# A change to a kernel

A Trainium2 kernel in raw Bass. Each change is traced through the code before it is run; then its result is given, and at the end why.

## The inputs

From the reference program:

~~~python
kernel_name = 'mk_xattn_ffn_d4_seqx_r8_7108c0'
~~~

The reference program's inputs, by name, type and shape:

~~~text
x: float32 [4, 512, 128]
ctx_1024: float32 [4, 77, 128]
mask_BxS2_bk0: bool [4, 77]
L0_xattn_Wq: float32 [128, 1024]
L0_xattn_Wk: float32 [128, 1024]
L0_xattn_Wv: float32 [128, 1024]
L0_xattn_Wo: float32 [1024, 128]
L0_xattn_bo: float32 [128]
L0_ffn_norm_weight: float32 [128]
L0_ffn_gate_weight: bfloat16 [8, 128]
L0_ffn_gate_bias: bfloat16 [8]
L0_ffn_mlp1_weight: bfloat16 [8, 256, 128]
L0_ffn_mlp1_bias: bfloat16 [8, 256]
L0_ffn_mlp2_weight: bfloat16 [8, 128, 128]
L0_ffn_mlp2_bias: bfloat16 [8, 128]
L1_xattn_wq_w: float32 [128, 128]
L1_xattn_wq_b: float32 [128]
L1_xattn_wk_w: float32 [128, 128]
L1_xattn_wk_b: float32 [128]
L1_xattn_wv_w: float32 [128, 128]
L1_xattn_wv_b: float32 [128]
L1_xattn_dense_w: float32 [128, 128]
L1_xattn_dense_b: float32 [128]
L1_ffn_Wr: float32 [128, 8]
L1_ffn_W1: float32 [8, 128, 512]
L1_ffn_W2: float32 [8, 512, 128]
L2_xattn_W: float32 [128, 256]
L2_xattn_b: float32 [128]
L2_ffn_W1: float32 [8, 128, 512]
L2_ffn_b1: float32 [8, 512]
L2_ffn_W2: float32 [8, 512, 128]
L2_ffn_b2: float32 [8, 128]
L3_xattn_W: float32 [128, 128]
L3_xattn_b: float32 [128]
L3_ffn_gate_w: float32 [8, 128]
L3_ffn_w1: float32 [8, 128, 128]
L3_ffn_w2: float32 [8, 128, 128]
L3_ffn_w3: float32 [8, 128, 128]
L3_ffn_w1s: float32 [1, 128, 128]
L3_ffn_w2s: float32 [1, 128, 128]
L3_ffn_w3s: float32 [1, 128, 128]
~~~

## The kernel

This version passes the check below. Parts that the changes do not touch are left out, as marked.

~~~python
# ... lines 1 to 3 stand in the diff
from contextlib import ExitStack
F32 = mybir.dt.float32
BF16 = mybir.dt.bfloat16
U8 = mybir.dt.uint8
I32 = mybir.dt.int32
ALU = mybir.AluOpType
ACT = mybir.ActivationFunctionType
AXX = mybir.AxisListType.X
P = 128
B, SEQ, D = 4, 512, 128
G, J = B, SEQ // P
T = G * J
M = 77
H = 16
DH0, DH1 = 64, D // H
HM = H * M
NK = -(-HM // P)
CH = [min(P, HM - P * k) for k in range(NK)]
HEADS = [(0, 5), (5, 10), (10, 16)]
E = 8
F = 512
FC = F // P
# ... lines 26 to 31 stand in the diff
NBLK = (T * P + E * (P - 1)) // P
NU = G + E * G
C3 = 3 * E
STAGES = ["a0", "f0", "a1", "f1", "a2", "f2", "a3", "f3"]
HEADED = ["a0", "a1"]
SIGNALS = {k: [(s, G) for s in STAGES] for k in ("st", "ln")}
SIGNALS |= {k: [(s, G) for s in STAGES if s != "f2"] for k in ("xt", "xte")}
SIGNALS |= {"ve": [(s, 1) for s in STAGES], "rstd": [(s, G) for s in STAGES]}
SIGNALS |= {"nv": [(s, 2) for s in STAGES]}
# ... lines 41 to 44 left out
SIGNALS |= {"mx": [(s, 3 * T) for s in HEADED], "exp": [("a0", T), ("a1", T), ("a3", G)],
# ... lines 46 to 64 left out
def later(n):
    return not isinstance(n, int) or n > 0
class Steps:
    def __init__(self, eng, sem, base=0):
        self.eng, self.sem, self.base, self.n = eng, sem, base, 0
# ... lines 70 to 73 left out
def build(nc, A, out):
    ctx = ExitStack()
    with ctx:
# ... lines 77 to 79 left out
        def sem(name):
            stage, _, signal = name.partition("_")
            if stage in STAGES and signal in SIGNALS:
                name = signal
            if name not in sems:
                sems[name] = ctx.enter_context(nc.semaphore(name))
            return sems[name]
        def at(name, n):
            stage, _, signal = name.partition("_")
            base = 1 if name in FROM_ONE or (stage in STAGES and signal in FROM_ONE) else 0
            for s, count in SIGNALS.get(signal, ()) if stage in STAGES else ():
                if s == stage:
                    return sem(name), n + base
                base += count
            assert stage not in STAGES or signal not in SIGNALS, name
            return sem(name), n + base
        def wait_for(eng, name, n):
            if not isinstance(n, int) or n > 0:
                eng.wait_ge(*at(name, n))
        X = sb("X", [P, T, D])
        xn = sb("xn", [P, T, D])
        xnT = sb("xnT", [P, G, SEQ])
# ... lines 102 to 107 left out
        ident = sb("ident", [P, P])
# ... lines 109 to 112 left out
        prT = sb("prT", [P, 2, NK * P])
# ... lines 114 to 133 left out
        vT = prT[:, :, :].rearrange("p a n -> p (a n)")[:, 0:8 * B * M].rearrange("p (c n) -> p c n", c=8)
        vstage = R2[0:M, 0:B * H * D].rearrange("p (b h n) -> p b h n", b=B, h=H)
        prbf = prb[:, :, :].rearrange("p a n -> p (a n)")
        kvT1 = prbf[:, 0:2 * B * M].rearrange("p (a n) -> p a n", a=2)
        vblk = prbf[:, 640:640 + 2 * HM].rearrange("p (a n) -> p a n", a=2)
        w3r = prbf[:, 3712:4096].rearrange("p (a n) -> p a n", a=3)
        zero = R1[:, B * HM:B * HM + F]
        csB = prbf[:, 3200:3200 + B * P].rearrange("p (b n) -> p b n", b=B)
        CT = prbf[0:C3, 0:T * P // 2].bitcast(BF16)
        Csp = prbf[:, 1024:1024 + T * C3 // 2].bitcast(BF16).rearrange("p (t c) -> p t c", t=T)
        hid = prbf[:, 2048:2048 + 4 * SEQ].rearrange("p (a n) -> p a n", a=4)
        sig = xn[:, :, :].rearrange("p t d -> p (t d)").rearrange("p (a n) -> p a n", a=4)
        mlpg = prT[:, 0, 0:2 * SEQ].rearrange("p (a n) -> p a n", a=2)
        mlpl = prT[:, 1, 0:2 * SEQ].rearrange("p (a n) -> p a n", a=2)
        srt1 = R2[:, 3456:3456 + T * D].rearrange("p (k n) -> p k n", k=T)
        res1 = R2[:, 5504:5504 + T * D].rearrange("p (k n) -> p k n", k=T)
        srt2 = R3[:, 0:NBLK * D].rearrange("p (k n) -> p k n", k=NBLK)
        res2 = R3[:, NBLK * D:2 * NBLK * D].rearrange("p (k n) -> p k n", k=NBLK)
        srtT = prbf[:, 0:NBLK * P]
        hid1 = prbf[:, 2048:2048 + 2 * FC * 256].rearrange("p (a c n) -> p a c n", a=2, c=FC)
        hid2 = prbf[:, NBLK * P:NBLK * P + 2 * FC * P].rearrange("p (a c n) -> p a c n", a=2, c=FC)
        back = prbf[:, 0:T * D].rearrange("p (t n) -> p t n", t=T)
        p3 = prbf[:, 2048:2048 + G * J * M].rearrange("p (g j m) -> p g j m", g=G, j=J)
        que2 = grpque[:, :, :, :].rearrange("p a j n -> p a (j n)")
# ... lines 158 to 167 left out
        m2T = sb("m2T", [P, E, P])
        wsel1 = m1T[:, :, :].rearrange("p a n -> p (a n)").bitcast(F32).rearrange("p (a n) -> p a n", a=2)
        wsel2 = m2T[:, :, :].rearrange("p (a c) n -> p a c n", a=2)
        b2pair = R2[:, 7552:7552 + E * D].rearrange("p (e n) -> p e n", e=E)
        m1br = sb("m1br", [E, 2 * P], BF16)
        m1bT = sb("m1bT", [P, 2, E])
# ... lines 174 to 188 left out
        pad = sb("pad", [P, 1])
# ... lines 190 to 221 left out
        accb = sb("accb", [P, J, D], BF16)
# ... lines 223 to 231 left out
        bank = [ctx.enter_context(nc.psum_tensor(f"bank{i}", [P, 512], F32)) for i in range(8)]
        def b4(i):
            return bank[i][:, :].rearrange("p (j n) -> p j n", j=4)
        def bb(i):
            return bank[i][:, :].bitcast(BF16).rearrange("p (j n) -> p j n", j=8)
# ... lines 237 to 250 left out
        def _(sp):
# ... lines 252 to 289 left out
            for b in range(B):
                sp.wait_ge(*at("prep_ev", J_VW + 4 * (b + 1)))
# ... lines 292 to 317 left out
            def sorted_rows(name, n_it, rows, srt, res, outs, per):
# ... lines 319 to 325 left out
                with sp.Fori(0, n_it) as k:
# ... lines 327 to 332 left out
            with sp.Fori(0, G) as g:
# ... lines 334 to 338 left out
        def _(pool):
# ... lines 340 to 342 left out
            c(pool.memset(ident[:, :], 0.0))
            c(pool.memset(zero[:, :], 0.0))
            c(pool.affine_select(out=ident[:, :], in_=ident[:, :], compare_op=ALU.not_equal, fill=1.0,
                                 base=0, pattern=[[-1, P]], channel_multiplier=1))
            c(pool.tensor_copy(identb[:, :], ident[:, :]))
# ... lines 348 to 360 left out
            c(pool.tensor_scalar(thr[:, :], kio[:, 0:T], float(P), None, ALU.mult))
# ... lines 362 to 376 left out
            def attention(name, bias):
                def scale(g, j):
                    t = J * g + j
                    pool.wait_ge(*at(name + "_rs", t + 1))
                    pool.tensor_tensor(prb[:, j, :].rearrange("p (h m) -> p h m", h=H),
                                       prb[:, j, :].rearrange("p (h m) -> p h m", h=H),
                                       rs[:, j % 2, :].unsqueeze(2).to_broadcast([P, H, M]),
                                       ALU.mult).then_inc(sem(name + "_p"), 1)
                def group(g, first):
                    pool.wait_ge(*at(name + "_ln", G))
                    pool.tensor_tensor(X4(g), X4(g), boB[:, bias, :].unsqueeze(1).to_broadcast([P, J, D]),
                                       ALU.add).then_inc(sem(name + "_xb"), 1)
                    for j in range(J):
                        if not (first and j == 0):
                            scale(*((g, j - 1) if j else (g - 1, J - 1)))
                group(0, True)
                with pool.Fori(1, G) as g:
# ... lines 394 to 396 left out
                    "p (j d) -> p j d", j=J)
            pow_rstd("a0")
            pool.wait_ge(*at("ld_later", 112))
            c(pool.tensor_copy(maskf[:, :, :].rearrange("p b m -> p (b m)"), maskw[:, :].bitcast(U8)))
            assert c.n == NCONST
            pool.wait_ge(*at("ld_bo", 48))
            attention("a0", 0)
            pow_rstd("f0")
            for g in range(G):
                pool.wait_ge(*at("f0_ms", g + 1))
                pool.tensor_tensor(gs[:, 1, J * g:J * (g + 1)], gs[:, 0, J * g:J * (g + 1)],
                                   nhalf[:, J * g:J * (g + 1)], ALU.pow).then_inc(sem("f0_rms"), 1)
            with pool.Fori(0, G) as g:
                for e in range(E):
# ... lines 411 to 418 stand in the diff
                pool.wait_ge(*at(name + "_idx", 1))
                pool.wait_ge(*at("zeroed", 16 * NZERO))
                for t in range(T):
                    pool.indirect_dma_start(out=rows, out_offset=bass.IndirectOffsetOnAxis(ap=idx[:, 0, t:t + 1], axis=0),
                                            in_=xn[:, t, :], in_offset=None).then_inc(sem(name + "_put"), 16)
            def collect(name, n, outs):
                pool.wait_ge(*at(name + "_yst", 16 * n))
                for t in range(T):
                    pool.indirect_dma_start(out=back[:, t, :], out_offset=None, in_=outs,
# ... lines 428 to 447 left out
            def first2(k, a):
                e = pool.value_load(tabi[0:1, k, a:a + 1], min_val=0, max_val=E - 1)
                if later(k):
                    pool.wait_ge(*at("f2_up", 2 * k + a - 1))
                pool.tensor_tensor(wsel1[:, a, :], w1_l2[:, e, :], one_bc, ALU.mult).then_inc(sem("f2_w1"), 1)
# ... lines 453 to 456 left out
            with pool.Fori(1, NBLK) as k:
# ... lines 458 to 463 left out
        def _(pe):
            job = [0]
            def begin(n):
                assert n == job[0]
                if n >= 8:
                    pe.wait_ge(*at("prep_ev", n - 7))
# ... lines 470 to 478 left out
            for b in range(B):
                i = pe.transpose(bank[k][:, b * M:(b + 1) * M], ctxr[:, b, :], ident[0:M, 0:M])
            end(i)
            pe.wait_ge(*at("ld_wq", 16))
            for a in range(2):
                k = begin(J_WQ + a)
                for c in range(4):
                    i = pe.transpose(b4(k)[:, c, :], wq[:, (4 * a + c) * P:(4 * a + c + 1) * P], ident[:, :])
                end(i)
            pe.wait_ge(*at("ld_wk", 16))
            pe.wait_ge(*at("prep_ev", J_CTX + 1))
# ... lines 490 to 492 left out
            for h in range(H):
                k = begin(J_A + h)
                o = DH0 * (h % 2)
                pe.wait_ge(*at("prep_ev", J_K + h // 2 + 1))
# ... lines 497 to 499 left out
            for a in range(4):
                i = pe.transpose(b4(k)[:, a, :], w4r[:, a, :], ident[:, :])
# ... lines 502 to 506 left out
            for a, jn in ((1, J_K1), (2, J_V1)):
                k = begin(jn)
                if a == 1:
                    pe.wait_ge(*at("prep_ev", J_W4 + 1))
                end(mm(bank[k][:, 0:B * M], w4T[:, a, :], ctxT[:, :]))
            pe.wait_ge(*at("ld_wo", 16))
            pe.wait_ge(*at("prep_ev", J_V + 8))
            for b in range(B):
                for q in range(4):
                    k = begin(J_VW + 4 * b + q)
                    for a, h in enumerate(HORD[4 * q:4 * q + 4]):
                        o = DH0 * (h % 2)
                        i = mm(b4(k)[0:M, a, :], vT[o:o + DH0, h // 2, b * M:(b + 1) * M], wo[o:o + DH0, h // 2, :])
                    end(i)
            for b in range(B):
                pe.wait_ge(*at("vblk", b + 1))
                for q in range(3):
                    k = begin(J_VB + 3 * b + q)
                    for kk in range(4 * q, min(4 * q + 4, NK)):
                        i = mm(b4(k)[0:CH[kk], kk % 4, :], vblk[:, b % 2, kk * P:kk * P + CH[kk]], w4T[:, 3, :])
# ... lines 527 to 529 left out
            for a in range(3):
                i = pe.transpose(b4(k)[:, a, :], w3r[:, a, :], ident[:, :])
# ... lines 532 to 534 left out
            pe.transpose(bank[k][:, 0:E], gw3r[:, :], ident[0:E, 0:E])
            end(pe.transpose(bank[k][:, E:E + E * FC], b1r[:, :], ident[0:E * FC, 0:E * FC]))
            pe.wait_ge(*at("ld_m", 32))
            for a in range(2):
                k = begin(J_M1 + a)
                for c in range(8):
                    n = 8 * a + c
                    i = pe.transpose(bb(k)[:, c, :], m1r[:, n // 2, (n % 2) * P:(n % 2 + 1) * P], identb[:, :])
                end(i)
            k = begin(J_M2)
            for c in range(E):
                i = pe.transpose(bb(k)[:, c, :], m2r[:, c, :], identb[:, :])
            end(i)
            k = begin(J_SMB)
            pe.transpose(bb(k)[:, 0, 0:E], gw0r[:, :], identb[0:E, 0:E])
            for a in range(2):
                i = pe.transpose(bb(k)[:, 0, E * (a + 1):E * (a + 2)], m1br[:, a:2 * P:2], identb[0:E, 0:E])
# ... lines 552 to 554 left out
            pe.wait_ge(*at("prep_ev", J_W3 + 1))
            for b in range(B):
                i = mm(b4(k)[:, b, :], csB[:, b, :], w3T[:, 1, :])
# ... lines 558 to 560 left out
            pe.wait_ge(*at("prep_ev", J_END))
            pe.wait_ge(*at("consts", NCONST))
            def turn(name):
                for g in range(G):
# ... lines 565 to 567 left out
                    for j in range(J):
                        i = pe.transpose(b4(6 + g % 2)[:, j, :], xn[:, J * g + j, :], ident[:, :])
                    i.then_inc(sem(name + "_xt"), 1)
            def attention(name, keys, vals, q_first):
                src = queT if q_first else grpT
                def scores(g, j, first):
                    t = J * g + j
                    for q, (h0, h1) in enumerate(HEADS):
                        if not (first and j == 0):
# ... lines 577 to 579 left out
                def turned(g, j, first, last=False):
                    t = J * g + j
                    pe.wait_ge(*(at(name + "_last", 1) if last else at(name + "_p", t + 1)))
                    for q in range(3):
                        if not first:
                            pe.wait_ge(*at(name + "_pte", 4 * t - 3 + (q if q < 2 else 3)))
                        for k in range(4 * q, min(4 * q + 4, NK)):
                            i = pe.transpose(b4(3 + q)[0:CH[k], k % 4, :], prb[:, j, k * P:k * P + CH[k]], ident[:, :])
                        i.then_inc(sem(name + "_pt"), 1)
                def values(g, j, first):
                    t = J * g + j
                    if not first:
# ... lines 592 to 594 left out
                    for k in range(NK):
                        if k in (0, 4, 8, 9):
                            pe.wait_ge(*at(name + "_pte", 4 * t + {0: 1, 4: 2, 8: 3, 9: 4}[k]))
                        i = mm(bank[6][:, 0:D], prT[0:CH[k], j % 2, k * P:(k + 1) * P],
                               vals[0:CH[k], g, k, :], k == 0, k == NK - 1)
                    i.then_inc(sem(name + "_out"), 1)
                def group(g, first):
# ... lines 602 to 604 left out
                    for j in range(J):
                        before = (g, 0, first) if j == J - 1 else None if first else (g - 1, j + 1, False)
# ... lines 607 to 610 left out
                        scores(g, j, first)
# ... lines 612 to 616 left out
                with pe.Fori(1, G) as g:
# ... lines 618 to 626 left out
            for g in range(G):
# ... lines 628 to 630 left out
                for j in range(J):
                    i = pe.transpose(bb(6 + g % 2)[:, j, :], nrm[:, J * g + j, :], identb[:, :])
# ... lines 633 to 639 left out
            def weight_rows(name):
                pe.wait_ge(*at(name + "_cs", 1))
                for a in range(2):
                    for t in range(8):
                        i = pe.transpose(bb(4 + a)[0:C3, t, :], Csp[:, 8 * a + t, :], identb[:, :])
                    i.then_inc(sem(name + "_ct"), 1)
                pe.wait_ge(*at(name + "_cte", 2))
            def spread(k, g, e):
                return mm(bank[k][:, :], sel[:, e, :], CT.rearrange("p (g n) -> p g n", g=G)[:, g, :])
# ... lines 649 to 655 stand in the diff
            def f0_down(g, e):
                if e == 0:
                    wait_for(pe, "f0_ob", g)
                pe.wait_ge(*at("f0_act", E * g + e + 1))
                for j in range(J):
                    i = mm(b4(6)[:, j, :], hid[:, e % 4, j * P:(j + 1) * P], m2T[:, e, :], e == 0 and j == 0,
                           e == E - 1 and j == J - 1)
                i.then_inc(sem("f0_dn"), 1)
                if e == 0:
                    for j in range(J):
                        mm(b4(6)[:, j, :], CT.rearrange("p (t n) -> p t n", t=T)[:, J * g + j, :], m2row[:, :],
# ... lines 667 to 669 left out
            def f0_group(g, first):
                for e in range(E):
                    f0_up(g, e)
                    if e >= 3:
                        f0_down(g, e - 3)
                    elif not first:
# ... lines 676 to 678 left out
                    elif not first:
                        f0_spread(g - 1, E - 1)
            f0_group(0, True)
            with pe.Fori(1, G) as g:
# ... lines 683 to 687 left out
            pe.wait_ge(*at("f0_x", G))
# ... lines 689 to 697 left out
            def turn_rows(name, srt, n):
                for g in range(0, n, 4):
# ... lines 700 to 702 left out
                    for k in range(g, min(g + 4, n)):
                        i = pe.transpose(b4(6 + g // 4 % 2)[:, k - g, :], srt[:, k, :], ident[:, :])
                    i.then_inc(sem(name + "_bt"), 1)
            def experts1():
                def up(i, a):
                    pe.wait_ge(*at("f1_w1", 2 * i + a + 1))
                    for q in range(2):
                        if later(i):
# ... lines 711 to 716 left out
                def down(i, a, last=False):
                    pe.wait_ge(*at("f1_w2", 2 * i + a + 1))
                    pe.wait_ge(*at("f1_h", 4 * i + 2 * a + 2))
                    if later(i):
                        pe.wait_ge(*at("f1_y", 2 * i + a - 1))
                    for r in range(2):
                        for c in range(FC):
                            x = mm(b4(4 + a)[:, r, :], hid1[:, a, c, r * P:(r + 1) * P], wsel2[:, a, c, :],
# ... lines 725 to 729 left out
                with pe.Fori(1, E // 2) as i:
# ... lines 731 to 735 left out
            def experts2():
                def up(k, a):
                    pe.wait_ge(*at("f2_w1", 2 * k + a + 1))
                    if later(k):
                        pe.wait_ge(*at("f2_h", 2 * k + a - 1))
                    for c in range(FC):
                        r = mm(b4(a)[:, c, :], wsel1[:, a, c * P:(c + 1) * P],
                               srtT[:, :].rearrange("p (k n) -> p k n", n=P)[:, k, :])
                    r.then_inc(sem("f2_up"), 1)
                def down(k, a):
                    pe.wait_ge(*at("f2_w2", 2 * k + a + 1))
                    pe.wait_ge(*at("f2_h", 2 * k + a + 1))
                    if later(k):
# ... lines 749 to 755 left out
                with pe.Fori(1, NBLK) as k:
# ... lines 757 to 773 left out
            for g in range(G):
                pe.wait_ge(*at("a2_xte", g + 1))
                for j in range(J):
                    i = mm(b4(g)[:, j, :], xnT[:, g, j * P:(j + 1) * P], w3T[:, 0, :])
# ... lines 778 to 800 left out
            def a3_turned(g):
# ... lines 802 to 804 left out
                for j in range(J):
                    i = pe.transpose(b4(6 + g % 2)[0:M, j, :], p3[:, g, j, :], ident[:, :])
                i.then_inc(sem("a3_pt"), 1)
            def a3_values(g):
# ... lines 809 to 811 left out
                for j in range(J):
                    i = mm(b4(g % 2)[:, j, :], prT[0:M, g % 2, j * P:(j + 1) * P], ctxr[:, g, :])
# ... lines 814 to 831 left out
            def f3_up(n, s, e, g):
                if e < E:
                    pe.wait_ge(*at("f3_sx", n - G + 1))
                    src = mlpl[:, s, :]
# ... lines 836 to 841 left out
            def f3_down(n, s, e, g):
# ... lines 843 to 845 left out
                for j in range(J):
                    i = mm(b4(6)[:, j, :], hid[:, s, j * P:(j + 1) * P], w2_l3[:, e, :], e in (0, E) and j == 0,
# ... lines 848 to 860 left out
            def f3_group(g, first, last):
                n = G + E * g
                for e in range(E):
# ... lines 864 to 870 left out
                    elif not first:
                        f3_down(n - 1, (E - 1) % 2, E - 1, g - 1)
            f3_group(0, True, False)
            with pe.Fori(1, G - 1) as g:
# ... lines 875 to 878 left out
        def _(act):
# ... lines 880 to 885 left out
            def ev(o, i, scale=1.0, inc=True):
                x = act.activation(o, i, ACT.Copy, scale=scale)
                if inc:
                    x.then_inc(sem("prep_ev"), 1)
            k = ready(J_CTX)
            ev(ctxT[:, :], bank[k][:, 0:B * M])
            for a in range(2):
                k = ready(J_WQ + a)
                ev(wqT[:, 4 * a:4 * a + 4, :], b4(k))
            for c in range(8):
                k = ready(J_K + c)
                ev(kT[:, c, :], bank[k][:, 0:B * M])
            for h in range(H):
                k = ready(J_A + h)
                ev(keys0[:, :, h * M:(h + 1) * M], bank[k][:, 0:B * M].rearrange("p (b m) -> p b m", b=B), DH0 ** -0.5)
            k = ready(J_W4)
            ev(w4T[:, :, :], b4(k))
            for c in range(8):
                k = ready(J_V + c)
                ev(vT[:, c, :], bank[k][:, 0:B * M])
            act.wait_ge(*at("ld_cols", 64))
            k = ready(J_K1)
            act.activation(kvT1[:, 0, :], bank[k][:, 0:B * M], ACT.Identity, bias=cols[:, 1:2]
                           ).then_inc(sem("prep_ev"), 1)
            k = ready(J_V1)
            act.activation(kvT1[:, 1, :], bank[k][:, 0:B * M], ACT.Identity, bias=cols[:, 2:3]
                           ).then_inc(sem("prep_ev"), 1)
            for b in range(B):
                for q in range(4):
                    k = ready(J_VW + 4 * b + q)
                    r = HORD[4 * q]
                    ev(vstage[:, b, r:r + 7:2, :], b4(k)[0:M, :, :])
            act.wait_ge(*at("vw_out", 16 * B))
            for b in range(B):
                for q in range(3):
                    k = ready(J_VB + 3 * b + q)
                    if q < 2:
                        ev(vals1[:, b, 4 * q:4 * q + 4, :], b4(k))
                    else:
                        ev(vals1[:, b, 8, :], b4(k)[:, 0, :], inc=False)
                        ev(vals1[0:CH[9], b, 9, :], b4(k)[0:CH[9], 1, :])
            k = ready(J_W3)
            ev(w3T[:, :, :], b4(k)[:, 0:3, :])
            k = ready(J_SM)
            ev(gw3T[:, :], bank[k][:, 0:E], inc=False)
            ev(b1T[:, :], bank[k][:, E:E + E * FC])
            for a in range(2):
# ... lines 933 to 942 stand in the diff
            act.activation(ypT[:, :], bank[k][:, 0:B * M], ACT.Relu, bias=cols[:, 3:4]).then_inc(sem("prep_ev"), 1)
            act.wait_ge(*at("prep_ev", J_END))
            def turned(name):
                for g in range(G):
                    act.wait_ge(*at(name + "_xt", g + 1))
                    act.activation(xnT[:, g, :], bank[6 + g % 2][:, :], ACT.Copy).then_inc(sem(name + "_xte"), 1)
            def group_buffer(name, g, used, n):
                act.wait_ge(*at(used, n))
                act.activation(grpT[:, :, :].rearrange("p j n -> p (j n)"), xnT[:, g, :], ACT.Copy
                               ).then_inc(sem(name + "_gt"), 1)
            def attention(name, q_first):
# ... lines 954 to 957 left out
                def evac(g, j, first):
                    t = J * g + j
                    if not first:
                        act.wait_ge(*at(name + "_out", t - 1))
                    for q in range(3):
                        act.wait_ge(*at(name + "_pt", 3 * t + q + 1))
                        if q < 2:
                            act.activation(prT[:, j % 2, 4 * q * P:(4 * q + 4) * P], bank[3 + q][:, :], ACT.Copy
                                           ).then_inc(sem(name + "_pte"), 1)
                        else:
                            act.activation(prT[:, j % 2, 8 * P:9 * P], b4(5)[:, 0, :], ACT.Copy
                                           ).then_inc(sem(name + "_pte"), 1)
                            act.activation(prT[0:CH[9], j % 2, 9 * P:10 * P], b4(5)[0:CH[9], 1, :], ACT.Copy
                                           ).then_inc(sem(name + "_pte"), 1)
                def group(g, first):
                    if q_first:
                        act.wait_ge(*at(name + "_q", g + 1))
                        act.wait_ge(*at(name + "_sc", 3 * J * g))
                        act.activation(queT[:, :, :].rearrange("p j n -> p (j n)"), bank[7][:, :], ACT.Identity,
                                       bias=cols[:, 0:1]).then_inc(sem(name + "_qe"), 1)
                    else:
                        group_buffer(name, g, name + "_sc", 3 * J * g)
                    for j in range(J):
                        if j == J - 1:
                            evac(g, 0, first)
                        elif not first:
# ... lines 984 to 988 left out
                with act.Fori(1, G) as g:
# ... lines 990 to 992 left out
            attention("a0", False)
            for g in range(G):
                act.wait_ge(*at("f0_ln", g + 1))
                for t in range(J * g, J * (g + 1)):
                    i = act.activation(nrm[:, t, :], xc[:, t, :], ACT.Square, accum_out=gs[:, 4, t:t + 1])
                i.then_inc(sem("f0_sq"), 1)
            for g in range(G):
                act.wait_ge(*at("f0_xt", g + 1))
                act.activation(nT[:, g, :], bb(6 + g % 2)[:, 0:4, :].rearrange("p j n -> p (j n)"), ACT.Copy
# ... lines 1002 to 1008 stand in the diff
                    act.activation(CT[:, 8 * P * a:8 * P * (a + 1)],
                                   bb(4 + a)[0:C3, :, :].rearrange("p j n -> p (j n)"), ACT.Copy
                                   ).then_inc(sem(name + "_cte"), 1)
            weight_rows("f0")
# ... lines 1013 to 1033 stand in the diff
                act.wait_ge(*at(name + "_gap", 1))
                act.activation(lg[:, :, :], lg[:, :, :], ACT.Exp).then_inc(sem(name + "_gexp"), 1)
            def rows_turned(name, n):
                for g in range(0, n, 4):
                    m = min(4, n - g)
                    act.wait_ge(*at(name + "_bt", g // 4 + 1))
                    act.activation(srtT[:, g * P:(g + m) * P], bank[6 + g // 4 % 2][:, 0:m * P], ACT.Copy
                                   ).then_inc(sem(name + "_bte"), 1)
            turned("f1")
            gates_exp("f1")
            rows_turned("f1", T)
            def relu1(i, a):
                for q in range(2):
                    act.wait_ge(*at("f1_up", 4 * i + 2 * a + q + 1))
                    if later(i):
# ... lines 1049 to 1053 left out
            with act.Fori(1, E // 2) as i:
# ... lines 1055 to 1058 left out
            def relu2(k, a):
                e = act.value_load(tabi[0:1, k, a:a + 1], min_val=0, max_val=E - 1)
                act.wait_ge(*at("f2_up", 2 * k + a + 1))
                if later(k):
                    act.wait_ge(*at("f2_dn", 2 * k + a - 1))
                for c in range(FC):
                    i = act.activation(hid2[:, a, c, :], b4(a)[:, c, :], ACT.Relu,
                                       bias=b1T[:, :].rearrange("p (e c) -> p e c", c=FC)[:, e, c:c + 1])
# ... lines 1067 to 1070 left out
            with act.Fori(1, NBLK) as k:
# ... lines 1072 to 1074 left out
            for s in range(G + 3):
                if s < G:
# ... lines 1077 to 1080 left out
                    act.activation(que2[:, g % 2, :], bank[4 + g % 2][:, :], ACT.Relu,
                                   bias=cols[:, 3:4]).then_inc(sem("a3_qe"), 1)
# ... lines 1083 to 1086 left out
                if 2 <= s <= G + 1:
# ... lines 1088 to 1091 left out
                    act.activation(prT[0:M, g % 2, 0:J * P], bank[6 + g % 2][0:M, :], ACT.Copy
# ... lines 1093 to 1095 left out
            def silu(n, s):
                act.wait_ge(*at("f3_up", n + 1))
                wait_for(act, "f3_hd", n - 1)
                act.activation(mlpg[:, s, :], bank[s][:, :], ACT.Silu).then_inc(sem("f3_silu"), 1)
# ... lines 1100 to 1104 left out
            with act.Fori(0, G) as g:
# ... lines 1106 to 1108 left out
        def _(dve):
            def bc3(ap, shape, ax):
                return ap.unsqueeze(ax).to_broadcast(shape)
            def copy_at(o, i):
                return dve.tensor_scalar(o, i, 1.0, None, ALU.mult)
# ... lines 1114 to 1117 left out
            def norm(name, dst=xn):
# ... lines 1119 to 1123 left out
                dve.tensor_scalar(mean[:, :], nv[:, 0, :], 0.5, None, ALU.mult)
                dve.tensor_tensor(nv[:, 3, :], nv[:, 1, :], nv[:, 1, :], ALU.mult)
                dve.tensor_scalar(nv[:, 4, :], nv[:, 2, :], 1.0 / D, LN_EPS, ALU.mult, ALU.add
                                  ).then_inc(sem(name + "_nv"), 1)
                dve.wait_ge(*at(name + "_nv", 2))
                dve.scalar_tensor_tensor(ve[:, :], nv[:, 3, :], 0.25, nv[:, 4, :], ALU.mult, ALU.add
# ... lines 1130 to 1136 left out
                for g in range(G):
                    dve.wait_ge(*at(name + "_rstd", g + 1))
                    for j in range(J):
                        t = J * g + j
                        i = dve.tensor_scalar(dst[:, t, :], X[:, t, :], mean[:, t:t + 1], rstd[:, t:t + 1],
                                              ALU.subtract, ALU.mult)
# ... lines 1143 to 1148 left out
            dve.wait_ge(*at("prep_ev", J_CTX + 1))
# ... lines 1150 to 1153 left out
            dve.wait_ge(*at("prep_ev", J_V1 + 1))
            dve.tensor_scalar(kvT1[:, 0, :], kvT1[:, 0, :], DH1 ** -0.5, None, ALU.mult).then_inc(sem("k1s"), 1)
            def by_head(o, src, b):
                return dve.tensor_tensor(o.rearrange("p (h m) -> p h m", h=H),
                                         bc3(src[:, b * M:(b + 1) * M], [P, H, M], 1),
                                         bc3(blk[:, :], [P, H, M], 2), ALU.mult)
# ... lines 1160 to 1168 left out
            dve.wait_ge(*at("prep_ev", J_END))
# ... lines 1170 to 1172 left out
            dve.tensor_scalar(maskf[:, :, :], maskf[:, :, :], MASKED, None, ALU.mult).then_inc(sem("rowc"), 1)
            dve.wait_ge(*at("rowc", 2))
            def attention(name, following):
                def soft(g, j, first):
# ... lines 1177 to 1182 left out
                    if not first:
# ... lines 1184 to 1196 left out
                def sums(g, j, first):
# ... lines 1198 to 1202 left out
                    if not (first and j < 2):
                        dve.wait_ge(*at(name + "_p", t - 1))
                    dve.reciprocal(rs[:, j % 2, :], sm[:, j % 2, :]).then_inc(sem(name + "_rs"), 1)
                def group(g, first):
                    for j in range(J):
                        if not first:
                            add(g - 1, j)
                        soft(g, j, first)
                        if j:
                            sums(g, j - 1, first)
                        elif not first:
                            sums(g - 1, J - 1, False)
                        if not first and j == J - 1:
# ... lines 1216 to 1218 left out
                with dve.Fori(1, G) as g:
# ... lines 1220 to 1223 left out
                dve.tensor_tensor(prb[:, J - 1, :].rearrange("p (h m) -> p h m", h=H),
                                  prb[:, J - 1, :].rearrange("p (h m) -> p h m", h=H),
                                  bc3(rs[:, (J - 1) % 2, :], [P, H, M], 2), ALU.mult).then_inc(sem(name + "_last"), 1)
# ... lines 1227 to 1234 left out
            def top(c, src, dst, m):
                c(dve.tensor_reduce(gs[:, m, :], src, AXX, ALU.max))
                c(dve.tensor_tensor(tA[:, :, :], src, bc3(gs[:, m, :], [P, T, E], 2), ALU.is_equal))
                c(dve.tensor_tensor(tA[:, :, :], tA[:, :, :], bc3(iota[:, :], [P, T, E], 1), ALU.mult))
                c(dve.tensor_reduce(gs[:, 11, :], tA[:, :, :], AXX, ALU.min))
                c(dve.tensor_tensor(dst, bc3(iota[:, :], [P, T, E], 1), bc3(gs[:, 11, :], [P, T, E], 2), ALU.is_equal))
            def top_two(c, src, m):
                top(c, src, oh[:, 0, :, :], m)
                c(dve.scalar_tensor_tensor(lg2[:, :, :], oh[:, 0, :, :], MASKED, src, ALU.mult, ALU.add))
# ... lines 1244 to 1246 left out
            for g in range(G):
                dve.wait_ge(*at("f0_sq", g + 1))
                dve.tensor_scalar(gs[:, 0, J * g:J * (g + 1)], gs[:, 4, J * g:J * (g + 1)], 1.0 / D, LN_EPS,
                                  ALU.mult, ALU.add).then_inc(sem("f0_ms"), 1)
            for g in range(G):
                dve.wait_ge(*at("f0_rms", g + 1))
                for j in range(J):
                    t = J * g + j
                    i = dve.scalar_tensor_tensor(nrm[:, t, :], xc[:, t, :], gs[:, 1, t:t + 1], nwB[:, :],
                                                 ALU.mult, ALU.mult)
# ... lines 1257 to 1267 left out
            c(dve.tensor_tensor(gs[:, 9, :], gs[:, 8, :], gs[:, 3, :], ALU.mult))
            for a in range(2):
                i = dve.tensor_tensor(oh[:, a, :, :], oh[:, a, :, :], bc3(gs[:, 8 + a, :], [P, T, E], 2), ALU.mult)
            c(i)
            c(dve.tensor_tensor(C[:, :, :], oh[:, 0, :, :], oh[:, 1, :, :], ALU.add))
            def split(name, c):
                c(dve.tensor_copy(Csp[:, :, 0:E], C[:, :, :]))
                c(dve.tensor_tensor(Cr[:, :, :], C[:, :, :], Csp[:, :, 0:E], ALU.subtract))
                c(dve.tensor_copy(Csp[:, :, E:2 * E], Cr[:, :, :]))
# ... lines 1277 to 1320 stand in the diff
            f0_weighted(G - 1, E - 1)
            f0_sum(G - 1)
            for g in range(G):
                dve.wait_ge(*at("f0_x", g + 1))
                stats("a1", g)
            norm("a1")
            attention("a1", "f1")
            def gates(name, c):
                dve.wait_ge(*at(name + "_lg", 1))
                dve.tensor_copy(lg[:, :, :], bank[5][:, 0:T * E].rearrange("p (t e) -> p t e", t=T)
                                ).then_inc(sem(name + "_lge"), 1)
                dve.wait_ge(*at(name + "_lge", 1))
                c(dve.tensor_reduce(gs[:, 0, :], lg[:, :, :], AXX, ALU.max))
# ... lines 1334 to 1338 left out
                c(dve.tensor_tensor(lg[:, :, :], lg[:, :, :], bc3(gs[:, 1, :], [P, T, E], 2), ALU.mult))
# ... lines 1340 to 1351 left out
            def chosen(c, m):
                c(dve.tensor_tensor(tA[:, :, :], tA[:, :, :], oh[:, 0, :, :], ALU.mult))
                c(dve.tensor_reduce(gs[:, m, :], tA[:, :, :], AXX, ALU.add))
            def summed(name, g, weight):
                dve.wait_ge(*at(f"{name}_got{g}", 16 * J))
                for j in range(J):
                    t = J * g + j
                    i = dve.scalar_tensor_tensor(X[:, t, :], back[:, t, :], weight(t), X[:, t, :], ALU.mult, ALU.add)
# ... lines 1360 to 1368 left out
            c(dve.tensor_scalar(gs[:, 5, :], gs[:, 11, :], float(E), float(CAP), ALU.add, ALU.mult))
            c(dve.tensor_tensor(gs[:, 6, :], gs[:, 5, :], gs[:, 3, :], ALU.add))
            c(dve.tensor_tensor(gs[:, 9, :], gs[:, 4, :], gs[:, 2, :], ALU.mult))
            c(dve.tensor_scalar(idx[:, 1, :], gs[:, 6, :], T * P - 1.0, None, ALU.min))
            c(dve.tensor_tensor(gs[:, 6, :], gs[:, 6, :], tok[:, :], ALU.subtract))
            c(dve.tensor_tensor(gs[:, 6, :], gs[:, 6, :], gs[:, 4, :], ALU.mult))
# ... lines 1375 to 1377 left out
            def weights1(i, a):
                if later(i):
                    dve.wait_ge(*at("f1_up", 4 * i + 2 * a - 2))
                copy_at(wsel1[:, a, :], w1_l1[:, 2 * i + a, :]).then_inc(sem("f1_w1"), 1)
                if later(i):
                    dve.wait_ge(*at("f1_dn", 2 * i + a - 1))
                copy_at(wsel2[:, a, :, :], w2_l1[:, 2 * i + a, :, :]).then_inc(sem("f1_w2"), 1)
            def result1(i, a):
                dve.wait_ge(*at("f1_dn", 2 * i + a + 1))
                copy_at(res1.rearrange("p (u r) d -> p u r d", r=2)[:, 2 * i + a, :, :], b4(4 + a)[:, 0:2, :]
# ... lines 1388 to 1390 left out
            with dve.Fori(1, E // 2) as i:
# ... lines 1392 to 1401 left out
            for g in range(G):
                dve.wait_ge(*at("a2_out", g + 1))
                dve.wait_ge(*at("a2_xb", g + 1))
                dve.tensor_tensor(grp(X[:, :, :], g), b4(g), grp(X[:, :, :], g), ALU.add).then_inc(sem("a2_x"), 1)
# ... lines 1406 to 1411 left out
            c(dve.tensor_scalar(gs[:, 1, :], gs[:, 0, :], -1.0, None, ALU.mult))
# ... lines 1413 to 1417 left out
            c(dve.tensor_scalar(gs[:, 3, :], gs[:, 0, :], 0.0, 2.0, ALU.is_ge, ALU.mult))
            c(dve.tensor_scalar(gs[:, 3, :], gs[:, 3, :], -1.0, None, ALU.add))
            c(dve.tensor_tensor(gs[:, 2, :], gs[:, 2, :], gs[:, 3, :], ALU.mult))
# ... lines 1421 to 1429 left out
            c(dve.tensor_tensor(cmp[:, :, 0:E], lowE[:, :, :], bc3(nblk[:, 0, :], [P, E, E], 1), ALU.mult))
            c(dve.tensor_reduce(nblk[:, 1, :], cmp[:, :, 0:E], AXX, ALU.add))
            c(dve.tensor_tensor(nblk[:, 2, :], nblk[:, 1, :], nblk[:, 0, :], ALU.add))
            c(dve.tensor_scalar(nblk[:, 1, :], nblk[:, 1, :], float(P), None, ALU.mult))
# ... lines 1434 to 1441 left out
            c(dve.tensor_scalar(tab[:, 1, :], tab[:, 0, :], E - 1.0, -float(E), ALU.is_equal, ALU.mult))
# ... lines 1443 to 1448 left out
            def second2(k, a):
                e = dve.value_load(tabi[0:1, k, a:a + 1], min_val=0, max_val=E - 1)
                if later(k):
# ... lines 1452 to 1465 left out
            with dve.Fori(1, NBLK) as k:
# ... lines 1467 to 1489 left out
            def a3_add(g):
                dve.wait_ge(*at("a3_out", g + 1))
                for j in range(J):
                    dve.scalar_tensor_tensor(X[:, J * g + j, :], b4(g % 2)[:, j, :],
                                             gs[:, 3 * (g % 2) + 2, j:j + 1], X[:, J * g + j, :],
                                             ALU.mult, ALU.add).then_inc(sem("a3_x"), 1)
# ... lines 1496 to 1510 left out
            c(dve.tensor_tensor(C[:, :, :], oh[:, 0, :, :], lg[:, :, :], ALU.mult))
            split("f3", c)
            def f3_hidden(n, s):
                dve.wait_ge(*at("f3_silu", n + 1))
                wait_for(dve, "f3_dn", n - 1)
                dve.tensor_tensor(hid[:, s, :], mlpg[:, s, :], bank[2 + s][:, :], ALU.mult
                                  ).then_inc(sem("f3_hd"), 1)
            def f3_sum(n, g, k):
# ... lines 1519 to 1521 left out
                dve.tensor_tensor(grp(X[:, :, :], g), b4(6), grp(X[:, :, :], g), ALU.add
                                  ).then_inc(sem("f3_x"), 1)
            def f3_scaled(n, s, g):
                dve.wait_ge(*at("f3_bc", n - G + 1))
                wait_for(dve, "f3_up", n - 1)
                dve.tensor_tensor(mlpl[:, s, :], xnT[:, g, :], bank[4 + s][:, :], ALU.mult
# ... lines 1528 to 1535 left out
            def f3_group(g, first, last):
                n = G + E * g
                for e in range(E):
# ... lines 1539 to 1543 left out
                    if e == 0 and not first:
                        f3_sum(n, g - 1, G)
            f3_group(0, True, False)
            with dve.Fori(1, G - 1) as g:
# ... lines 1548 to 1556 left out
def kernel(**inputs):
    import concourse.bacc as _bacc
    from concourse.bass_utils import run_bass_kernel_spmd as _run
# ... lines 1560 to 1567 left out
    out = nc.dram_tensor("out_0", (B, SEQ, D), F32, kind="ExternalOutput").ap()
# ... lines 1569 to 1571 left out
~~~

## The check

Each version is built for the chip and then run in the instruction-level simulator with its race detector on. The run must end, and the outputs must be finite and agree with the reference within bounds. A version can fail by a data race, a semaphore race, a deadlock, NaN or inf, wrong values, a read of memory that it has not written, or a refusal by the build. The simulator fills memory that was never written with NaN and refuses most reads of bytes that still belong to an earlier tile.

## Change 1, to the kernel above

~~~diff
--- before.py
+++ after.py
@@ -1,3 +1,4 @@
+import math
 import numpy as np
 import concourse.bass as bass
 from concourse import mybir
@@ -26,6 +27,7 @@
 CAP = T * P // E
 LN_EPS = 1e-5
 LIMIT, ALPHA = 7.0, 1.702
+TOP = ALPHA * LIMIT / (1.0 + math.exp(-ALPHA * LIMIT))
 MASKED = -1e30
 NZERO = T // 4 + 6
 NCONST = 25
@@ -411,8 +413,8 @@
                     n = E * g + e
                     pool.wait_ge(*at("f0_sg", n + 1))
                     pool.wait_ge(*at("f0_wl", n + 1))
-                    pool.tensor_tensor(hid[:, e % 4, :], hid[:, e % 4, :], sig[:, e % 4, :],
-                                       ALU.mult).then_inc(sem("f0_act"), 1)
+                    pool.scalar_tensor_tensor(hid[:, e % 4, :], sig[:, e % 4, :], TOP, hid[:, e % 4, :],
+                                              ALU.min, ALU.mult).then_inc(sem("f0_act"), 1)
             pow_rstd("a1")
             attention("a1", 1)
             def dispatch(name, rows):
@@ -649,7 +651,7 @@
             weight_rows("f0")
             def f0_up(g, e):
                 n = E * g + e
-                wait_for(pe, "f0_gv", n - 1)
+                wait_for(pe, "f0_sg", n - 1)
                 mm(bank[e % 2][:, :], m1T[:, 2 * e, :], nT[:, g, :])
                 wait_for(pe, "f0_lv", n - 1)
                 mm(bank[2 + e % 2][:, :], m1T[:, 2 * e + 1, :], nT[:, g, :]).then_inc(sem("f0_up"), 1)
@@ -933,10 +935,11 @@
                 k = ready(J_M1 + a)
                 ev(m1T[:, 8 * a:8 * a + 8, :], bb(k))
             k = ready(J_M2)
-            ev(m2T[:, :, :], bb(k))
+            ev(m2T[:, :, :], bb(k), 1.0 / ALPHA)
             k = ready(J_SMB)
             ev(gw0T[:, :], bb(k)[:, 0, 0:E], inc=False)
-            ev(m1bT[:, :, :].rearrange("p a e -> p (a e)"), bb(k)[:, 0, E:3 * E])
+            ev(m1bT[:, 0, :], bb(k)[:, 0, E:2 * E], ALPHA, inc=False)
+            act.activation(m1bT[:, 1, :], bb(k)[:, 0, 2 * E:3 * E], ACT.Copy, bias=1.0).then_inc(sem("prep_ev"), 1)
             k = ready(J_ROW)
             ev(rowc[:, :, :], b4(k), 1.0 / M)
             k = ready(J_YP)
@@ -1002,7 +1005,7 @@
                                ).then_inc(sem("f0_xte"), 1)
             act.wait_ge(*at("f0_gap", 1))
             act.activation(gs[:, 3, :], gs[:, 2, :], ACT.Exp).then_inc(sem("f0_gexp"), 1)
-            act.activation(pad[:, :], ident[:, 0:1], ACT.Sigmoid)
+            act.activation(pad[:, :], ident[:, 0:1], ACT.Silu)
             def weight_rows(name):
                 for a in range(2):
                     act.wait_ge(*at(name + "_ct", a + 1))
@@ -1013,21 +1016,22 @@
             def f0_unit(g, e):
                 n, s = E * g + e, e % 2
                 act.wait_ge(*at("f0_up", n + 1))
-                wait_for(act, "f0_sg", n - 1)
-                wait_for(act, "f0_gl", n - 1)
-                act.activation(mlpg[:, s, :], bank[s][:, :], ACT.Identity, bias=m1bT[:, 0, e:e + 1]
-                               ).then_inc(sem("f0_gv"), 1)
-                wait_for(act, "f0_wl", n - 1)
-                act.activation(mlpl[:, s, :], bank[2 + s][:, :], ACT.Identity, bias=m1bT[:, 1, e:e + 1]
-                               ).then_inc(sem("f0_lv"), 1)
-                act.wait_ge(*at("f0_gb", n + 1))
                 wait_for(act, "f0_act", n - 3)
-                act.activation(sig[:, e % 4, :], mlpg[:, s, :], ACT.Sigmoid, scale=ALPHA).then_inc(sem("f0_sg"), 1)
+                act.activation(sig[:, e % 4, :], bank[s][:, :], ACT.Silu, bias=m1bT[:, 0, e:e + 1], scale=ALPHA
+                               ).then_inc(sem("f0_sg"), 1)
+            def f0_rounded(g):
+                act.wait_ge(*at("f0_dn", E * (g + 1)))
+                if later(g):
+                    act.wait_ge(*at("f0_x", g))
+                act.activation(accb[:, :, :], b4(6), ACT.Copy).then_inc(sem("f0_ob"), 1)
             for e in range(E):
                 f0_unit(0, e)
             with act.Fori(1, G) as g:
                 for e in range(E):
                     f0_unit(g, e)
+                    if e == 3:
+                        f0_rounded(g - 1)
+            f0_rounded(G - 1)
             act.activation(pad[:, :], ident[:, 0:1], ACT.Exp)
             attention("a1", True)
             def gates_exp(name):
@@ -1277,44 +1281,33 @@
                 c(dve.tensor_tensor(Cr[:, :, :], Cr[:, :, :], Csp[:, :, E:2 * E], ALU.subtract))
                 dve.tensor_copy(Csp[:, :, 2 * E:3 * E], Cr[:, :, :]).then_inc(sem(name + "_cs"), 1)
             split("f0", c)
-            def f0_clamped(g, e):
+            def f0_linear(g, e):
                 n, s = E * g + e, e % 2
-                dve.wait_ge(*at("f0_gv", n + 1))
-                dve.tensor_scalar(mlpg[:, s, :], mlpg[:, s, :], LIMIT, None, ALU.min).then_inc(sem("f0_gb"), 1)
-                dve.wait_ge(*at("f0_lv", n + 1))
-                dve.tensor_scalar(mlpl[:, s, :], mlpl[:, s, :], -LIMIT, LIMIT, ALU.max, ALU.min
-                                  ).then_inc(sem("f0_lb"), 1)
-            def f0_product(g, e):
-                n, s = E * g + e, e % 2
-                dve.wait_ge(*at("f0_gb", n + 1))
-                dve.wait_ge(*at("f0_lb", n + 1))
-                dve.scalar_tensor_tensor(mlpl[:, s, :], mlpl[:, s, :], 1.0, mlpg[:, s, :], ALU.add, ALU.mult
-                                         ).then_inc(sem("f0_gl"), 1)
+                dve.wait_ge(*at("f0_up", n + 1))
+                dve.tensor_scalar(mlpl[:, s, :], bank[2 + s][:, :], m1bT[:, 1, e:e + 1], LIMIT + 1.0, ALU.add, ALU.min
+                                  ).then_inc(sem("f0_lv"), 1)
             def f0_weighted(g, e):
                 n, s = E * g + e, e % 2
                 dve.wait_ge(*at("f0_sp", n + 1))
-                dve.wait_ge(*at("f0_gl", n + 1))
+                dve.wait_ge(*at("f0_lv", n + 1))
                 wait_for(dve, "f0_dn", n - 3)
-                dve.tensor_tensor(hid[:, e % 4, :], mlpl[:, s, :], bank[4 + s][:, :], ALU.mult
-                                  ).then_inc(sem("f0_wl"), 1)
+                dve.scalar_tensor_tensor(hid[:, e % 4, :], mlpl[:, s, :], 1.0 - LIMIT, bank[4 + s][:, :],
+                                         ALU.max, ALU.mult).then_inc(sem("f0_wl"), 1)
             def f0_sum(g):
-                dve.wait_ge(*at("f0_dn", E * (g + 1)))
+                dve.wait_ge(*at("f0_ob", g + 1))
                 c = Steps(dve, sem("f0_fin"), g)
-                dve.tensor_scalar(accb[:, :, :], b4(6), 1.0, None, ALU.mult).then_inc(sem("f0_ob"), 1)
-                dve.wait_ge(*at("f0_ob", g + 1))
                 c(dve.tensor_tensor(accb[:, :, :], accb[:, :, :], grp(xc[:, :, :], g), ALU.add))
                 dve.tensor_tensor(grp(X[:, :, :], g), accb[:, :, :], grp(X[:, :, :], g), ALU.add
                                   ).then_inc(sem("f0_x"), 1)
             def f0_group(g, first):
                 for e in range(E):
-                    if e == 3 and not first:
-                        f0_sum(g - 1)
-                    f0_clamped(g, e)
+                    f0_linear(g, e)
                     if e:
                         f0_weighted(g, e - 1)
                     elif not first:
                         f0_weighted(g - 1, E - 1)
-                    f0_product(g, e)
+                    if e == 4 and not first:
+                        f0_sum(g - 1)
             f0_group(0, True)
             with dve.Fori(1, G) as g:
                 f0_group(g, False)
~~~

### Trace

1. Hunks in order.
 - `TOP` = silu(ALPHA·LIMIT), about 11.914.
 - Pool's f0 product becomes `scalar_tensor_tensor` on `hid`/`sig`, still incrementing `f0_act`.
 - PE's wait for banks 0/1 moves from `f0_gv` to `f0_sg`.
 - Preparation scales `m2T` by 1/ALPHA and `m1bT[:,0]` by ALPHA, and adds 1 to `m1bT[:,1]`.
 - The ACT warm-up becomes Silu.
 - `f0_unit` becomes one Silu from `bank[s]` to `sig`; `f0_rounded` on ACT copies bank 6 to `accb` and increments `f0_ob`.
 - DVE gets `f0_linear` (bank 2+s to `mlpl`, `f0_lv`), a fused `f0_weighted`, and `f0_sum` at e == 4. `f0_gv`, `f0_gb`, `f0_lb`, `f0_gl` vanish.

2. Is the algebra equal? Before, with z = gate + b: g = min(z,7), then (clamp(l,-7,7)+1)·g·sigmoid(ALPHA·g). The Trainium skill gives ACTIVATE as func(scale·in + bias), so Silu sees ALPHA·x + ALPHA·b = ALPHA·z and yields ALPHA·z·sigmoid(ALPHA·z). Silu rises on positive arguments and is at most 0 on negative ones, so `min` with `TOP` equals clamping z at 7. The factor ALPHA is cancelled by `ev(m2T[:, :, :], bb(k), 1.0 / ALPHA)`. The linear part is x+(b+1), min 8, then max -6, which is clamp(l)+1. Equal.

3. Does the 1/ALPHA reach something it should not? The second-layer bias goes through `m2row`, not `m2T`, so it stays unscaled. `wsel2` is a view of `m2T`, but `weights1` overwrites it from `w2_l1`. `m2T` has the default dtype of `sb`, and its [P,E,P] shape is viewed without bitcast as `wsel2`, while `m1T`, declared otherwise, needs `.bitcast(F32)`; that fits fp32.

4. Preparation slices: the SMB bank holds gw0 in 0:E, a=0 (even rows, gate) in E:2E, a=1 in 2E:3E. The new reads match. Increments: previously one for `m1bT`; now `inc=False` plus one explicit `.then_inc(sem("prep_ev"), 1)`, still one per job. ACT and DVE both wait for `prep_ev` at `J_END`, after that increment, before f0 reads `m1bT`.

5. Banks 0/1: unit n reads `bank[s]` on ACT and increments `f0_sg`. `f0_up(2)` waits for 1, hence unit 0 done; n=17 waits for 16, hence unit 15 done, the previous user of that slot; n=31 waits for 30. Banks 2/3: DVE reads and increments `f0_lv`, and PE waits `n - 1`. The second matmul carries `f0_up`, and matmuls complete in order, so both readers see both banks.

6. `mlpl`: DVE writes it in linear(n), waits `f0_lv` n+1 before weighted(n), then linear(n+2) rewrites the slot. Was the removed ACT wait on `f0_wl` needed? Writer and reader are now one engine, in the order linear(n+1), weighted(n), linear(n+2). VectorE is strict FIFO, both stream 512 elements in the same order and both have a PSUM input, so a later write does not pass the earlier read. The genuine read-after-write has its wait.

7. `mlpl` aliases `prT`, used by a0. First DVE write follows `f0_up` 1, on PE after all a0 matmuls of that queue. Closed. `sig` aliases `xn`; ACT's first write no longer waits for `f0_gb`, but `f0_up` 1 follows PE's `f0_cs` wait in `weight_rows("f0")`, and DVE's split is behind all earlier DVE work; PE's own reads of `xn` precede too.

8. `sig` slots: unit 4 waits `f0_act` 1, so Pool has read slot 0. Unit 31 waits 28, so unit 27. `hid`: weighted(4) waits `f0_dn` 1, Pool waits for both `f0_sg` and `f0_wl`, then multiplies in place. DVE's rewrite is behind `f0_dn`, itself behind `f0_act`.

9. Pool operand legality: output and inputs are SBUF fp32, the scalar an immediate, no PSUM. The argument order (in0, scalar, in1, op0, op1) is the one DVE uses. The Trainium skill does not say whether GpSimd has this instruction; it remains a residual doubt for the build. On DVE, `f0_weighted` has one PSUM input and `f0_linear` one, within the limit of one. ACT.Copy with an immediate bias is likewise an affine.

10. `accb` and bank 6. `f0_rounded(g)` waits `f0_dn` 8(g+1): 8, 16, 24, 32. In-order matmuls include the bias rows issued after e=0. PE's next group waits `wait_for(pe, "f0_ob", g)`, so bank 6 is not written during the copy. DVE's sum waits `f0_ob` g+1; ACT's rewrite of `accb` waits `f0_x` g. At loop trip g=1 the argument is g-1=0 and the wait is for 0, met. Single increment on `f0_fin` per sum still matches base g.

11. Could the new ACT wait deadlock? Trip g=1: ACT does units 8–11, then waits `f0_dn` 8. Unit 11 needs `f0_up` 12, and PE issues `f0_up(1,3)` before `f0_down(1,0)`. f0_up(11) needs `f0_sg` 10 and `f0_lv` 10, neither behind `f0_rounded`. Down 7 needs `f0_act` 8, needing weighted(7), which DVE runs right after linear(8). PE's lines for e < 3 are partly left out; with downs trailing by three, down 7 falls at e=2, ahead of `f0_up(1,3)`. PE then holds at down 8 for `f0_ob` 1, which ACT gives after unit 11.

12. DVE on the same trip: linear(12) needs `f0_up` 13, issued after down 8 passes; weighted(11) needs its spread, which no longer depends on the sum; then `f0_sum(0)` needs `f0_ob` 1. Had the sum run before linear(12), nothing would change. Trip g=3: `f0_rounded(2)` needs `f0_x` 2 from f0_sum(1), done in DVE's trip 2 at e=4. Tail: `f0_rounded(3)` needs `f0_dn` 32, whose chain needs DVE's `f0_weighted(3,7)`, placed before `f0_sum(3)`. No cycle.

13. Semaphore offsets: the counts for lv, sg, ob stay 32, 32, 4 in use, and the incrementing engine moves only for lv and ob; removed names have no printed waiter left. The lines of the `SIGNALS` table are partly left out.

14. Weighing: no fault follows from the printed lines. The riskiest new access is ACT's write of `accb` and read of bank 6, closed by `act.wait_ge(*at("f0_x", g))` and PE's `f0_ob` wait. Remaining doubt is the build accepting the Pool instruction. The forecast is that the check will be met.

Verdict before the run: it passes the check (chance of passing: 84 in 100).

### Result

The version was refused by the build.

~~~text
ValueError: I-348: Engine Pool is invalid for TensorScalarPtr instruction. Must be DVE. A scalar_tensor_tensor runs only on the Vector engine (DVE), and the compiler refuses the program. Use nc.vector.scalar_tensor_tensor
  line 1562, in kernel: build(nc, args, out)
  line 340, in build: @block.gpsimd
  line 416, in _: pool.scalar_tensor_tensor(hid[:, e % 4, :], sig[:, e % 4, :], TOP, hid[:, e % 4, :],
~~~

## Trying a fix

The build refuses line 416, `pool.scalar_tensor_tensor(hid[:, e % 4, :], ...)`, with I-348: the instruction, called TensorScalarPtr in the message, runs only on DVE. Change 1 put it there in place of a Pool `tensor_tensor`, to fold `min` with `TOP` into the product. Step 9 left this as a doubt for the build. A repair that keeps the product on Pool must still bound `sig` by `TOP` before it, with instructions that Pool has. Pool already runs `tensor_scalar` and `tensor_tensor`, so splitting the operation there leaves ACT's and DVE's work alone. The product then reads what the clamp wrote, so it needs a wait of its own; the vacated `f0_gb`, once per unit, supplies it. No other printed Pool line issues `scalar_tensor_tensor`.

~~~diff
--- before.py
+++ after.py
@@ -413,7 +413,10 @@
                     n = E * g + e
                     pool.wait_ge(*at("f0_sg", n + 1))
+                    pool.tensor_scalar(sig[:, e % 4, :], sig[:, e % 4, :], TOP, None, ALU.min
+                                       ).then_inc(sem("f0_gb"), 1)
+                    pool.wait_ge(*at("f0_gb", n + 1))
                     pool.wait_ge(*at("f0_wl", n + 1))
-                    pool.scalar_tensor_tensor(hid[:, e % 4, :], sig[:, e % 4, :], TOP, hid[:, e % 4, :],
-                                              ALU.min, ALU.mult).then_inc(sem("f0_act"), 1)
+                    pool.tensor_tensor(hid[:, e % 4, :], hid[:, e % 4, :], sig[:, e % 4, :],
+                                       ALU.mult).then_inc(sem("f0_act"), 1)
             pow_rstd("a1")
             attention("a1", 1)
~~~

Both Pool instructions keep to SBUF operands. `f0_gb` rises 32 times as before change 1, so its count in f0 is unchanged, and Pool's wait follows the instruction that meets it. ACT rewrites a `sig` slot only after `f0_act`, which now follows clamp and product. The remaining risk is a second fault that the refusal hid, most likely DVE reusing `mlpl` with no wait between weighted(n) and linear(n+2), or the Copy with a bias. Chance of passing: 82 in 100.

The patched version failed with a data race.

~~~text
RaceCondition: Single-core race (core 0)
WRITE(prT) without proper synchronization with prior op READ(prT) which is DVE instruction #284, but this WRITE is only synchronized with DVE instructions through #282.
Prior Instruction I-4895 : DVE TensorScalarPtr wait:S[f0_lv]>=1 out=[dt.float32@prb_set+2048:[[4928, 128], [1, 512]]] in=[dt.float32@prT_set+1280:[[2560, 128], [1, 512]], -6, dt.float32@bank4_set:[[512, 128], [1, 512]]] op0=AluOpType.max reverse0=False op1=AluOpType.mult reverse1=False apply_transpose=False is_tensor_scalar_addr=False is_scalar_tensor_tensor=True is_tensor_tensor_scan=False negate_second_output=False  update:S[f0_wl]++1
[cut]
~~~

### A second try, on top of the first

The first try's cause held and the build refusal is gone; a data race that it hid now shows. The prior READ, DVE #284, is `f0_weighted`: it waits `f0_lv` 1, reads `prT_set+1280`, which is `mlpl` slot 0, beside `bank4`, and updates `f0_wl`; so it is unit 0's. The WRITE knows DVE only through #282. The message is cut before the later instruction, likely `f0_linear` of unit 2, which rewrites that slot. DVE runs linear(2), then weighted(1); nothing makes linear(2) wait for weighted(0), and queue order, on which step 6 relied, is not accepted. Change 1 dropped `wait_for(act, "f0_wl", n - 1)` when the writer became DVE. The repair returns that count to `f0_linear`, the only printed writer of `mlpl` in f0, covering both slots.

~~~diff
--- before.py
+++ after.py
@@ -1288,4 +1288,5 @@
                 n, s = E * g + e, e % 2
                 dve.wait_ge(*at("f0_up", n + 1))
+                wait_for(dve, "f0_wl", n - 1)
                 dve.tensor_scalar(mlpl[:, s, :], bank[2 + s][:, :], m1bT[:, 1, e:e + 1], LIMIT + 1.0, ALU.add, ALU.min
                                   ).then_inc(sem("f0_lv"), 1)
~~~

linear(n) now waits for weighted(n-2), which DVE has already issued; weighted(n-1) comes after it in program order, so the wait neither deadlocks nor meets an uncounted increment ahead of it. At n = 8g in the loop the counted units belong to the previous trip. No count changes. Left are other reuses that the race stopped short of, chiefly ACT's `accb` copy and the start of a1, whose printed waits appear complete. Chance of passing: 86 in 100.

The patched version passed the check.

The run confirms both mends together: Pool's clamp and product with `f0_gb` between them, and `f0_linear`'s wait on `f0_wl`; the patched version was not run on a chip. The patch cures both faults. It gives up the clamp and product as one Pool instruction, and DVE's freedom to start linear(n) before weighted(n-2) completes. The message is cut before the later instruction, but the printed lines fit `f0_linear` of unit 2. Its `f0_up` wait reaches DVE only through PE's wait for `f0_lv` 1. In DVE's order linear(0), linear(1), weighted(0), with weighted(0) as #284, that increment comes from #282, where the report stops.

## Why change 1 failed

Two rules decide the case. By the message, `scalar_tensor_tensor` runs only on the Vector engine; memory space, waits and the immediate play no part. Before the change the same place held `pool.tensor_tensor` with `ALU.mult`, which the build accepts on Pool.

The second rule comes from the race report: where DVE rewrites a slot that an earlier DVE instruction reads, the check wants a semaphore wait that covers the read, or an explicit drain between the two. The order in the queue alone does not satisfy it. Before the change ACT wrote `mlpl`, and its `wait_for(act, "f0_wl", n - 1)` covered the read by the weighted product two units earlier. When the writer moved to DVE, that wait went with the old writer and nothing took its place until the second try.

The trace in hindsight. Step 9 met the place of the first fault and called it "a residual doubt for the build". It checked memory space, dtype and argument order, but did not settle whether the instruction exists on Pool, and step 14 gave that open doubt too little weight.

The printed code gave a strong sign. Every other printed `scalar_tensor_tensor` is issued by `dve`. Pool's printed compute calls are `memset`, `affine_select`, `tensor_copy`, `tensor_scalar` and `tensor_tensor`. That pattern is no proof, but it put the new call outside everything that the passing kernel had shown legal.

Step 6 met the second fault and closed it wrongly for this check. It asked "Was the removed ACT wait on `f0_wl` needed?" and let strict FIFO order on VectorE answer. The race report rejects that answer, and the patched version passes with the same count waited for on DVE. The words of step 14, "no fault follows from the printed lines", are therefore false: the race follows from them.

Step 14 named the `accb` copy as the riskiest access. The patched version left the copy and its waits as the change wrote them, and it passed.

To carry over. When a change gives an engine an instruction that the passing kernel never issues there, check that this engine has it before tracing its waits. When a buffer's writer moves onto its reader's engine, here DVE, see that some wait, direct or through another engine, or an explicit drain still covers the earlier read: the check did not take DVE's queue order in its place.
